# A change to a kernel

A Trainium2 kernel in raw Bass. Each change is traced through the code before it is run; then its result is given, and at the end why.

## The inputs

From the reference program:

~~~python
kernel_name = 'mk_lm_tower_d4_tok_ids256_r4_a9d2ee'
~~~

The reference program's inputs, by name, type and shape:

~~~text
x: int32 [16, 256]
L0_tok_emb: float32 [50257, 64]
L0_tok_W: float32 [64, 64, 9]
L0_tok_b: float32 [64]
L0_attn_Wq: float32 [64, 64]
L0_attn_Wkv: float32 [128, 64]
L0_attn_Wproj: float32 [64, 64]
L0_attn_bproj: float32 [64]
L0_ffn_route_id: int32 [64]
L0_ffn_Wi: float32 [128, 64]
L0_ffn_bi: float32 [128]
L0_ffn_Wr: float32 [2, 16, 128, 128]
L0_ffn_br: float32 [2, 16, 128]
L0_ffn_Ws: float32 [2, 1, 128, 128]
L0_ffn_bs: float32 [2, 1, 128]
L0_ffn_Wo: float32 [64, 128]
L0_ffn_bo: float32 [64]
L1_attn_Wq: float32 [64, 64]
L1_attn_bq: float32 [64]
L1_attn_Wk: float32 [64, 64]
L1_attn_bk: float32 [64]
L1_attn_Wv: float32 [64, 64]
L1_attn_bv: float32 [64]
L1_attn_Wl: float32 [64, 64]
L1_attn_bl: float32 [64]
L1_attn_gamma: float32 [64]
L1_attn_beta: float32 [64]
L1_ffn_gamma: float32 [64]
L1_ffn_beta: float32 [64]
L1_ffn_Wr: float32 [64, 8]
L1_ffn_br: float32 [8]
L1_ffn_W1: float32 [8, 64, 128]
L1_ffn_b1: float32 [8, 128]
L1_ffn_W2: float32 [8, 128, 64]
L1_ffn_b2: float32 [8, 64]
L2_attn_W_Q: float32 [256, 64]
L2_attn_W_K: float32 [64, 64]
L2_attn_W_V: float32 [64, 64]
L2_attn_wq: float32 [4, 64]
L2_attn_wk: float32 [64]
L2_attn_wv: float32 [64]
L2_attn_Wg0: float32 [64, 128]
L2_attn_bg0: float32 [64]
L2_attn_Wg1: float32 [64, 128]
L2_attn_bg1: float32 [64]
L2_attn_Wout: float32 [64, 128]
L2_attn_bout: float32 [64]
L2_ffn_router_w: float32 [8, 64]
L2_ffn_w1: float32 [8, 64, 64]
L2_ffn_b1: float32 [8, 64]
L2_ffn_w2: float32 [8, 64, 64]
L2_ffn_b2: float32 [8, 64]
L3_attn_h0: float32 [64, 64, 1]
L3_attn_numerators: float32 [2, 64, 64, 8]
L3_attn_denumerator: float32 [64, 64, 8]
L3_ffn_attention_mask: float32 [8, 1, 1, 1024]
L3_ffn_wr: float32 [64, 1]
L3_ffn_br: float32 [1]
L3_ffn_w1: float32 [64, 256]
L3_ffn_b1: float32 [256]
L3_ffn_w2: float32 [256, 64]
L3_ffn_b2: float32 [64]
~~~

## The kernel

This version passes the check below. Parts that the changes do not touch are left out, as marked.

~~~python
from contextlib import ExitStack
import concourse.bass as bass
from concourse import mybir
F32 = mybir.dt.float32
BF16 = mybir.dt.bfloat16
I32 = mybir.dt.int32
ALU = mybir.AluOpType
ACT = mybir.ActivationFunctionType
AX = mybir.AxisListType.X
P = 128
B, T, D = 16, 256, 64
CHUNKS = B // 2
U = T // P
G4 = 2 * U
CW = G4 * D
W = 4
ITERS = CHUNKS // W
KS = 9
KC = KS * D // P
EPS = 1e-5
NORM_SEMAPHORES = "norm_halves norm_sums norm_scaled norm_var norm_rstd norm_centred normed"
# ... lines 22 to 28 left out
def chunk_of(H, it, w):
    return H[:, bass.ds(it * (W * CW) + w * CW, CW)]
def groups(ap):
    return ap.rearrange("p (g f) -> p g f", f=D)
def diagonal(ap, n, step, width):
    out = ap[:, 0:n * width].rearrange("p (n k) -> p n k", k=width).copy()
# ... lines 35 to 42 left out
def staircase(engine, stages, depth, then=None):
    def one_round(it, ahead):
        for n in range(W - 1, W - 1 + depth):
# ... lines 46 to 48 left out
            if then:
                then(it, ahead, n)
# ... lines 51 to 55 left out
def rouse(nc, C, bank, count):
    for _ in range(count):
        nc.tensor.transpose(bank[:, 0:P], C["ident"], C["ident"])
def ladder(stages, spacing, then=None):
    for n in range(spacing * (CHUNKS - 1) + max(k for k, _ in stages) + 1):
        for k, stage in stages:
            if n >= k and (n - k) % spacing == 0 and (n - k) // spacing < CHUNKS:
                stage((n - k) // spacing)
        if then:
            then(n)
class NormBuffers:
    def __init__(self, nc, ctx, prefix):
        def buf(name, shape):
            return ctx.enter_context(nc.sbuf_tensor(f"{prefix}_{name}", shape, F32))
        n = W * G4
        self.st = buf("halves", [P, n, 6])
        self.gap, self.mean, self.var, self.rstd = (buf(x, [P, n]) for x in ("gap", "mean", "var", "rstd"))
        self.xc, self.xn = buf("xc", [P, W, G4, D]), buf("xn", [P, W, G4, D])
class Norm:
    def __init__(self, nc, prefix, buffers):
        self.S = semaphores(nc, prefix, NORM_SEMAPHORES)
        self.st, self.gap, self.mean, self.var, self.rstd, self.xc, self.xn = (
            buffers.st, buffers.gap, buffers.mean, buffers.var, buffers.rstd, buffers.xc, buffers.xn)
        self.prepared, self.centre_only = False, False
        self.gain, self.eps = 1.0, EPS
def norm_halves(nc, S, x_of, N, w):
    for g in range(G4):
        ins = nc.vector.bn_stats(N.st[:, w * G4 + g, :], x_of(w)[:, g, :])
    if w == W - 1:
        ins.then_inc(S["norm_halves"], 1)
def norm_stats(nc, v, S, x_of, N, it):
    for w in range(W):
        norm_halves(nc, S, x_of, N, w)
    norm_sums(nc, v, S, N, it)
def norm_sums(nc, v, S, N, it):
    v.wait_ge(S["norm_halves"], it + 1)
    mean_e, mean_o, m2_e, m2_o = (N.st[:, :, k] for k in (1, 4, 2, 5))
    nc.vector.tensor_tensor(N.gap[:], mean_e, mean_o, ALU.subtract).then_inc(S["norm_sums"], 1)
    nc.vector.tensor_tensor(N.mean[:], mean_e, mean_o, ALU.add).then_inc(S["norm_sums"], 1)
    nc.vector.tensor_tensor(N.var[:], m2_e, m2_o, ALU.add).then_inc(S["norm_sums"], 1)
    v.wait_ge(S["norm_sums"], it * 3 + 3)
    nc.vector.tensor_tensor(N.gap[:], N.gap[:], N.gap[:], ALU.mult).then_inc(S["norm_scaled"], 1)
    nc.vector.tensor_scalar(N.mean[:], N.mean[:], 0.5, None, ALU.mult).then_inc(S["norm_scaled"], 1)
    nc.vector.tensor_scalar(N.var[:], N.var[:], N.gain / D, N.eps, ALU.mult, ALU.add).then_inc(S["norm_scaled"], 1)
    v.wait_ge(S["norm_scaled"], it * 3 + 3)
    nc.vector.scalar_tensor_tensor(N.var[:], N.gap[:], N.gain * 0.25, N.var[:], ALU.mult, ALU.add).then_inc(S["norm_var"], 1)
# ... lines 102 to 104 left out
def norm_centre(nc, v, S, x_of, N, xc):
    for w in range(W):
        nc.vector.tensor_tensor(xc[:, w], x_of(w), bcast(N.mean[:, w * G4:(w + 1) * G4], 2, D), ALU.subtract)\
            .then_inc(S["norm_centred"], 1)
def norm_scale(nc, v, S, N, xc, xn, it):
    for w in range(W):
        v.wait_ge(S["norm_centred"], it * W + w + 1)
        v.wait_ge(S["norm_rstd"], it + 1)
        nc.vector.tensor_tensor(xn[:, w], xc[:, w], bcast(N.rstd[:, w * G4:(w + 1) * G4], 2, D), ALU.mult)\
            .then_inc(S["normed"], 1)
def norm_apply(nc, v, S, x_of, N, xc, xn, it):
    norm_centre(nc, v, S, x_of, N, xc)
    norm_scale(nc, v, S, N, xc, xn, it)
def prepare_next(nc, v, H, C, stats, apply):
    N, x_of = C.next_norm, lambda w: groups(chunk_of(H, 0, w))
    N.prepared = True
    if stats:
        norm_stats(nc, v, N.S, x_of, N, 0)
    if apply and N.centre_only:
        norm_centre(nc, v, N.S, x_of, N, N.xc)
    elif apply:
        norm_apply(nc, v, N.S, x_of, N, N.xc, N.xn, 0)
def prepare_next_rstd(nc, pool, C):
    norm_rstd(nc, pool, C.next_norm.S, C, C.next_norm, 0)
def token_convolution(nc, H, PS, C, dram):
    with ExitStack() as ctx:
        S = semaphores(nc, "tok",
                        "const ids windows_read winT_low winT_high winT_ps0 winT_ps1 winT2_low winT2_high "
                        "tailT yT_ps yT y_ps h_new")
        sb = lambda name, shape, dt=F32: ctx.enter_context(nc.sbuf_tensor(name, shape, dt))
        ids = sb("tok_ids", [P, CHUNKS * G4], I32)
        slots = W + 2
        win = sb("tok_windows", [P, slots, G4, KS * D])
        winT = sb("tok_windowsT", [P, W, KC, G4 * P])
        tailT = sb("tok_tailsT", [P, W, U * P])
# ... lines 140 to 145 stand in the diff
        def _(sp):
# ... lines 147 to 157 stand in the diff
            nc.gpsimd.memset(C.minus_half[:], -0.5).then_inc(S["const"], 1)
            pool.wait_ge(S["ids"], 16)
            for c in range(CHUNKS):
                if c >= slots:
                    pool.wait_ge(S["windows_read"], c - slots + 1)
                for g in range(G4):
                    at = c * G4 + g
                    nc.gpsimd.indirect_dma_start(
                        win[:, c % slots, g, :], None, dram["emb"],
                        bass.IndirectOffsetOnAxis(ap=ids[:, at:at + 1], axis=0)).then_inc(gathered[c], 16)
            pool.wait_ge(S["const"], 1)
            prepare_next_rstd(nc, pool, C)
        @block.tensor
        def _(pe):
# ... lines 172 to 250 stand in the diff
        S = semaphores(nc, "lin",
                        "ones qk_ps neg expneg qk ctx_ps cm attn_ps den inv a aT_ps aT proj_ps proj h_new xT_ps xT v_ps "
                        "v1")
        sb = lambda name, shape, dt=F32: ctx.enter_context(nc.sbuf_tensor("lin_" + name, shape, dt))
        N, xc, xn = C.norm, C.norm.xc, C.norm.xn
        S.update(N.S)
        PARTS_OF = P // 8
        WIDE = P + PARTS_OF
        xT = sb("xT", [P, W, U, P])
        neg = sb("neg", [P, W, 2, U * P])
        qk = sb("qk", [P, W, 2, U * P])
        v1 = sb("v1", [P, W, U, WIDE])
        cm = sb("cm", [P, W, WIDE])
        den = sb("den", [P, W, U, PARTS_OF])
        inv = sb("inv", [P, W, U, PARTS_OF])
        a = sb("a", [P, W, U, P])
        aT = sb("aT", [P, W, U, P])
        block = ctx.enter_context(nc.Block())
        hx = lambda it: (lambda w: groups(chunk_of(H, it, w)))
# ... lines 270 to 276 stand in the diff
            if not N.prepared:
                norm_rstd(nc, pool, S, C, N, 0)
            pool.wait_ge(C.sem("early"), C.count("early"))
            for c in range(CHUNKS - 1):
                C.experts.add_shared(pool, nc.gpsimd.tensor_tensor, c)
                C.experts.add_bias(nc, C, c)
                if c == 0:
                    norm_rstd(nc, pool, S, C, N, 1)
            prepare_next_rstd(nc, pool, C)
            C.experts.add_shared(pool, nc.gpsimd.tensor_tensor, CHUNKS - 1)
            C.experts.add_bias(nc, C, CHUNKS - 1)
        @block.vector
        def _(v):
            def negative_parts(c):
                w = c % W
                v.wait_ge(S["qk_ps"], c + 1)
                nc.vector.tensor_scalar(neg[:, w], PS[w][:, 0, :].rearrange("p (a n) -> p a n", a=2),
                                        0.0, None, ALU.min).then_inc(S["neg"], 1)
            def elu(c):
                w = c % W
                v.wait_ge(S["expneg"], c + 1)
                nc.vector.scalar_tensor_tensor(qk[:, w].rearrange("p a n -> p (a n)"), PS[w][:, 0, :], 0.0,
                                               neg[:, w].rearrange("p a n -> p (a n)"), ALU.max, ALU.add)\
                    .then_inc(S["qk"], 1)
            def mask_context(c):
                w = c % W
                v.wait_ge(S["ctx_ps"], c + 1)
                nc.vector.tensor_tensor(cm[:, w], PS[w][:, 1, 0:WIDE], C["lin_mask"], ALU.mult).then_inc(S["cm"], 1)
            def divide(c):
                w = c % W
                v.wait_ge(S["attn_ps"], c + 1)
                nc.vector.tensor_scalar(den[:, w], attended(w)[:, :, P:], 1e-6, None, ALU.max).then_inc(S["den"], 1)
# ... lines 309 to 314 left out
            def add_output(c):
                w = c % W
                v.wait_ge(S["proj_ps"], c + 1)
                y = groups(PS[w][:, 1, 0:CW])
                nc.vector.tensor_tensor(y, y, bcast(C["lin_b"], 1, G4), ALU.add).then_inc(S["proj"], 1)
                v.wait_ge(S["proj"], c + 1)
                x = groups(H[:, c * CW:(c + 1) * CW])
                nc.vector.tensor_tensor(x, x, y, ALU.add).then_inc(S["h_new"], 1)
            def then(n):
                if n == 27:
                    norm_stats(nc, v, S, hx(1), N, 1)
                    norm_centre(nc, v, S, hx(1), N, xc)
                if 75 <= n < 75 + W * 28 and n % 28 == 19:
                    w = (n - 75) // 28
                    v.wait_ge(S["h_new"], w + 1)
                    norm_halves(nc, C.next_norm.S, hx(0), C.next_norm, w)
                if n == 168:
                    v.wait_ge(S["normed"], CHUNKS)
                    norm_sums(nc, v, C.next_norm.S, C.next_norm, 0)
                    C.next_norm.prepared = True
                if n == 252:
                    prepare_next(nc, v, H, C, False, True)
            if not N.prepared:
# ... lines 338 to 340 left out
            nc.vector.tensor_tensor(C.experts.shared[:].rearrange("p (l n) -> p l n", l=2),
                                    C["rff_shared"].rearrange("p (l n) -> p l n", l=2),
                                    bcast(C["ident"], 1, 2), ALU.add).then_inc(C.experts.shared_ready, 1)
            ladder([(34, mask_context), (14, negative_parts), (75, add_output), (22, elu), (54, divide)], 28, then)
            v.wait_ge(S["h_new"], CHUNKS)
        @block.scalar
        def _(act):
            def copy_xT(c):
                w = c % W
                act.wait_ge(S["xT_ps"], c + 1)
                nc.scalar.copy(xT[:, w].rearrange("p u q -> p (u q)"), PS[w][:, 0, 0:U * P]).then_inc(S["xT"], 1)
            def copy_v(c):
                w = c % W
                act.wait_ge(S["v_ps"], c + 1)
                nc.scalar.copy(v1[:, w, :, 0:P], PS[w][:, 1, 0:U * P].rearrange("p (u n) -> p u n", u=U))\
# ... lines 356 to 360 left out
            def copy_aT(c):
                w = c % W
                act.wait_ge(S["aT_ps"], c + 1)
                nc.scalar.copy(aT[:, w].rearrange("p u q -> p (u q)"), PS[w][:, 1, 0:U * P]).then_inc(S["aT"], 1)
            def normalise(c):
# ... lines 366 to 370 left out
                for g in range(G4):
                    at = c * G4 + g
                    ins = nc.scalar.activation(xn[:, c, g], xc[:, c, g], ACT.Identity, scale=N.rstd[:, at:at + 1])
                ins.then_inc(S["normed"], 1)
            ladder([(3, copy_xT), (62, copy_aT), (17, copy_v), (19, exponentials), (78, normalise)], 28)
        @block.tensor
        def _(pe):
            ident = C["ident"]
            pe.wait_ge(C.sem("base"), C.count("base"))
            pe.wait_ge(C.sem("early"), C.count("early"))
            def turn_x(c):
# ... lines 382 to 385 left out
                for u in range(U):
                    ins = nc.tensor.transpose(PS[w][:, 0, u * P:(u + 1) * P],
                                              xn[:, w, 2 * u:2 * u + 2, :].rearrange("p g f -> p (g f)"), ident)
# ... lines 389 to 398 left out
            def values(c):
                w = c % W
                if c >= W:
                    pe.wait_ge(S["h_new"], c - W + 1)
# ... lines 403 to 422 left out
            def turn_attended(c):
                w = c % W
                pe.wait_ge(S["a"], c + 1)
                for u in range(U):
                    ins = nc.tensor.transpose(PS[w][:, 1, u * P:(u + 1) * P], a[:, w, u, :], ident)
# ... lines 428 to 435 left out
            ladder([(0, turn_x), (30, context), (60, turn_attended), (8, queries_keys), (15, values), (73, project),
# ... lines 437 to 439 left out
SEG = 64
SEGS = 2 * T // SEG
RW = 2 * HID + 2
class Experts:
    def __init__(self, nc, ctx, dram):
        self.nc, self.dram, self.routes = nc, dram, {}
        self.route = ctx.enter_context(nc.sbuf_tensor("rff_route", [1, CHUNKS * SEGS], I32))
        self.routed = ctx.enter_context(nc.sbuf_tensor("rff_routed", [P, CHUNKS, SEGS, RW], F32))
# ... lines 448 to 450 left out
        self.bias = ctx.enter_context(nc.sbuf_tensor("rff_bias", [P, CHUNKS, 2, SEGS], F32))
# ... lines 452 to 455 left out
    def read_routes(self, sp, count):
        sp.wait_ge(self.route_loaded, 16)
        for at in range(count):
            self.routes[at] = self.expert_of(sp, at)
    def load_route(self, sp):
        sp.dma_start(self.route[:], self.dram["route"]).then_inc(self.route_loaded, 16)
    def load(self, sp, chunks):
        sp.wait_ge(self.route_loaded, 16)
        for c in chunks:
            for j in range(SEGS):
                at = c * SEGS + j
                e = self.routes.pop(at) if at in self.routes else self.expert_of(sp, at)
                sp.dma_start(self.routed[:, c, j, :], self.dram["routed"][bass.ds(e * P, P), :]).then_inc(self.loaded[c], 16)
    def add_shared(self, engine, add, c):
        engine.wait_ge(self.shared_ready, 1)
        engine.wait_ge(self.loaded[c], 16 * SEGS)
        w = self.routed[:, c, :, 0:2 * HID]
        add(w, w, bcast(self.shared[:], 1, SEGS), ALU.add).then_inc(self.added[c], 1)
    def add_bias(self, nc, C, c):
        nc.gpsimd.tensor_tensor(self.bias[:, c], self.routed[:, c, :, 2 * HID:].rearrange("p j l -> p l j"),
                                bcast(C["rff_bs"], 2, SEGS), ALU.add).then_inc(self.added[c], 1)
def routed_ffn(nc, H, PS, C, dram):
    with ExitStack() as ctx:
        S = semaphores(nc, "rff",
                        "h_new z0_ps z1_ps z0 z1 o_ps xT_ps xT hid_ps h0 h1 h2 oT_ps oT")
        sb = lambda name, shape, dt=F32: ctx.enter_context(nc.sbuf_tensor("rff_" + name, shape, dt))
        N, xc, xn = C.norm, C.norm.xc, C.norm.xn
        S.update(N.S)
        bias = C.experts.bias
# ... lines 485 to 487 left out
        routed = C.experts.routed
        block = ctx.enter_context(nc.Block())
        hx = lambda it: (lambda w: groups(chunk_of(H, it, w)))
        @block.sync
        def _(sp):
            C.load(sp, "m1")
        @block.gpsimd
        def _(pool):
            pool.wait_ge(C.sem("early"), C.count("early"))
            if not N.prepared:
# ... lines 498 to 501 left out
        def _(v):
# ... lines 503 to 506 left out
            def add_biases(it, l):
                for w in range(W):
                    v.wait_ge(C.experts.added[it * W + w], 2)
# ... lines 510 to 514 left out
            def add_outputs(it):
                for w in range(W):
                    v.wait_ge(S["o_ps"], it * W + w + 1)
                    x = hx(it)(w)
                    nc.vector.tensor_tensor(x, x, groups(PS[w][:, 1, 0:CW]), ALU.add).then_inc(S["h_new"], 1)
            if not N.prepared:
                normalise(0)
            norm_stats(nc, v, S, hx(1), N, 1)
            norm_centre(nc, v, S, hx(1), N, xc)
            add_biases(0, 0)
            norm_scale(nc, v, S, N, xc, xn, 1)
            add_biases(0, 1)
            add_outputs(0)
            v.wait_ge(S["h_new"], W)
            prepare_next(nc, v, H, C, True, False)
            next_x = lambda w: groups(chunk_of(H, 0, w))
            norm_centre(nc, v, C.next_norm.S, next_x, C.next_norm, xc)
            add_biases(1, 0)
            norm_scale(nc, v, C.next_norm.S, C.next_norm, xc, xn, 0)
            add_biases(1, 1)
            add_outputs(1)
            v.wait_ge(S["h_new"], CHUNKS)
        @block.scalar
        def _(act):
            act.wait_ge(C.sem("early"), C.count("early"))
            with act.Fori(0, ITERS) as it:
                for w in range(W):
                    act.wait_ge(S["xT_ps"], it * W + w + 1)
                    nc.scalar.copy(xT[:, w], PS[w][:, 0, 0:U * P]).then_inc(S["xT"], 1)
# ... lines 544 to 558 left out
        def _(pe):
            ident = C["ident"]
            first = C["rff_wi"]
            pe.wait_ge(C.sem("early"), C.count("early"))
            for it in range(ITERS):
                for w in range(W):
                    pe.wait_ge(S["normed"], it * W + w + 1)
                    for u in range(U):
                        ins = nc.tensor.transpose(PS[w][:, 0, u * P:(u + 1) * P],
                                                  xn[:, w, 2 * u:2 * u + 2, :].rearrange("p g f -> p (g f)"), ident)
                    ins.then_inc(S["xT_ps"], 1)
                for w in range(W):
                    pe.wait_ge(S["xT"], it * W + w + 1)
                    if it:
                        pe.wait_ge(S["h_new"], (it - 1) * W + w + 1)
# ... lines 574 to 577 left out
                for l in range(2):
                    for w in range(W):
                        pe.wait_ge(S["h0"] if l == 0 else S["h1"], it * W + w + 1)
                        pe.wait_ge(C.experts.added[it * W + w], 2)
                        for j in range(SEGS):
# ... lines 583 to 594 left out
                for w in range(W):
                    pe.wait_ge(C.sem("base"), C.count("base"))
                    pe.wait_ge(S["oT"], it * W + w + 1)
                    for u in range(U):
                        at = slice(u * P, (u + 1) * P)
                        ins = nc.tensor.transpose(PS[w][:, 1, at], oT[:, w, at], ident)
                    ins.then_inc(S["o_ps"], 1)
def batchnorm_attention(nc, H, PS, C, dram):
    with ExitStack() as ctx:
        S = semaphores(nc, "bna",
                        "h_plus_x bn_var bn_rstd v_ps v score_ps top bound probT_ps probT_low inv out_ps "
                        "scaled attn FT no_sum lower_sum halves aggregated sum1_ps sum1_moved sum2 sum2_ps spread_ps "
                        "bn_mean bn_gap bn_spread bn_gain centred y_ps h_new xT_ps xT qk_ps qk prob probT_high aT_ps aT attnT_ps y")
        sb = lambda name, shape, dt=F32: ctx.enter_context(nc.sbuf_tensor("bna_" + name, shape, dt))
        N, xc, xn = C.norm, C.norm.xc, C.norm.xn
# ... lines 610 to 619 left out
        scaled = sb("scaled", [P, W, G4, D])
        attn = sb("attn", [P, W, G4, D])
# ... lines 622 to 626 left out
        both = sb("both", [P, 2])
# ... lines 628 to 630 left out
        hx = lambda it: (lambda w: groups(chunk_of(H, it, w)))
# ... lines 632 to 634 left out
        y_banks = [PS[0][:, 1, 0:CW], PS[1][:, 0, 0:CW], PS[1][:, 1, 0:CW]]
        @block.sync
        def _(sp):
            C.load(sp, "coef")
            C.denominators.load(sp)
        @block.gpsimd
        def _(pool):
# ... lines 642 to 646 left out
            if not N.prepared:
# ... lines 648 to 656 left out
        def _(vec):
            vec.wait_ge(C.sem("early"), C.count("early"))
            def add_bv(it, w):
                vec.wait_ge(S["v_ps"], it * W + w + 1)
                nc.vector.tensor_tensor(v[:, w].rearrange("p u (h f) -> p (u h) f", h=2), groups(PS[w][:, 1, 0:CW]),
                                        bcast(C["bna_bv"], 1, G4), ALU.add).then_inc(S["v"], 1)
# ... lines 663 to 673 left out
            def scale_rows(it, w):
                vec.wait_ge(S["inv"], it * W + w + 1)
                vec.wait_ge(S["out_ps"], it * W + w + 1)
                nc.vector.tensor_tensor(scaled[:, w].rearrange("p (u h) f -> p u h f", u=U),
                                        PS[w][:, 1, 0:CW].rearrange("p (u h f) -> p u h f", u=U, h=2),
                                        bcast(inv[:, w].rearrange("p (h u) -> p u h", h=2), 3, D), ALU.mult)\
                    .then_inc(S["scaled"], 1)
            def add_bl(it, w):
                vec.wait_ge(S["scaled"], it * W + w + 1)
                nc.vector.tensor_tensor(attn[:, w], scaled[:, w], bcast(C["bna_bl"], 1, G4), ALU.add)\
# ... lines 684 to 699 left out
            def then(it, ahead, n):
                if ahead and n == 3:
                    norm_centre(nc, vec, S, hx(it + 1), N, xc)
                if ahead and n == 4:
                    vec.wait_ge(S["h_plus_x"], it * W + W)
                    norm_scale(nc, vec, S, N, xc, xn, it + 1)
            if not N.prepared:
                norm_stats(nc, vec, S, hx(0), N, 0)
                norm_apply(nc, vec, S, hx(0), N, xc, xn, 0)
            staircase(vec, stages, 7, then)
# ... lines 710 to 740 left out
            for c in range(CHUNKS):
                at = slice(c * CW, (c + 1) * CW)
                vec.wait_ge(S["y_ps"], c + 1)
                nc.vector.tensor_tensor(H[:, at], H[:, at], y_banks[c % 3], ALU.add).then_inc(S["h_new"], 1)
                if c + W < CHUNKS:
                    centre_channels(c + W)
                if c == W - 1:
                    vec.wait_ge(S["h_new"], W)
                    prepare_next(nc, vec, H, C, True, False)
            prepare_next(nc, vec, H, C, False, True)
        @block.scalar
        def _(act):
            act.wait_ge(C.sem("early"), C.count("early"))
            def copy_xT(it, w):
                act.wait_ge(S["xT_ps"], it * W + w + 1)
                nc.scalar.copy(xT[:, w], PS[w][:, 0, 0:U * P]).then_inc(S["xT"], 1)
# ... lines 757 to 768 left out
            def copy_probT(it, w):
                act.wait_ge(S["probT_ps"], it * W + w + 1)
                nc.scalar.copy(probT[:, w, 1, :], PS[w][:, 1, :]).then_inc(S["probT_high"], 1)
            def copy_aT(it, w):
                act.wait_ge(S["aT_ps"], it * W + w + 1)
                nc.scalar.copy(aT[:, w], PS[w][:, 0, 0:T]).then_inc(S["aT"], 1)
            def copy_FT(it, w):
                act.wait_ge(S["attnT_ps"], it * W + w + 1)
                nc.scalar.copy(FT[:, bass.ds(it * (W * T) + w * T, T)], PS[w][:, 0, 0:T]).then_inc(S["FT"], 1)
# ... lines 778 to 789 left out
        def _(pe):
            ident = C["ident"]
            pe.wait_ge(C.sem("base"), C.count("base"))
            pe.wait_ge(C.sem("early"), C.count("early"))
            def turn_x(it, w):
# ... lines 795 to 797 left out
                for u in range(U):
                    ins = nc.tensor.transpose(PS[w][:, 0, u * P:(u + 1) * P],
                                              xn[:, w, 2 * u:2 * u + 2, :].rearrange("p g f -> p (g f)"), ident)
# ... lines 801 to 818 left out
            def turn_prob(it, w):
                pe.wait_ge(S["prob"], it * W + w + 1)
                for half in range(2):
                    for kt in range(U):
                        for u in range(U):
                            at = (kt * U + u) * P
                            ins = nc.tensor.transpose(PS[w][:, half, at:at + P],
                                                      prob[:, w, half * U + u, kt * P:(kt + 1) * P], ident)
# ... lines 827 to 842 left out
            def turn_output(it, w):
                pe.wait_ge(S["attn"], it * W + w + 1)
                for u in range(U):
                    ins = nc.tensor.transpose(PS[w][:, 0, u * P:(u + 1) * P],
                                              attn[:, w, 2 * u:2 * u + 2, :].rearrange("p g f -> p (g f)"), ident)
# ... lines 848 to 868 left out
            for c in range(CHUNKS):
# ... lines 870 to 872 left out
                if c >= 3:
                    pe.wait_ge(S["h_new"], c - 2)
                for u in range(U):
                    at = c * T + u * P
                    ins = nc.tensor.transpose(y_banks[c % 3][:, u * P:(u + 1) * P], junk[:, at:at + P], ident)
# ... lines 878 to 880 left out
            rouse(nc, C, PS[0][:, 0, :], 4)
# ... lines 882 to 884 left out
PAIR = 2 * T
NP = CHUNKS // 2
class GateBuffers:
    def __init__(self, sb):
        small, wide = [P, W * G4], [P, W * G4, E8]
# ... lines 890 to 893 left out
class Gating:
    def __init__(self, nc, v, S, prio, t):
        self.nc, self.v, self.S, self.t = nc, v, S, t
        self.prio = bcast(prio, 1, W * G4)
# ... lines 898 to 925 left out
class Plan:
    def __init__(self, stats, apply, turn, copy, logits, gate, parts, expand):
        self.stats, self.apply, self.turn, self.copy, self.logits, self.gate, self.parts, self.expand = (
            stats, apply, turn, copy, logits, gate, parts, expand)
AHEAD = {
    128: Plan(stats=0, apply=2, turn=(5, 7), copy=(6, 8), logits=9, gate=(10, 11, 12), parts=13, expand=(14, 15)),
    64: Plan(stats=0, apply=1, turn=(2, 3), copy=(3, 4), logits=4, gate=(5, 5, 6), parts=6, expand=(7, 7)),
}
def gelu_moe(nc, H, PS, C, dram, pre, hid, again):
# ... lines 935 to 937 left out
    with ExitStack() as ctx:
        S = semaphores(nc, pre,
                       "y_ps h_plus_x h_new gw_read yT b2_split b2 logit_ps exp gate parts parts_zero identb "
                       "gT_ps gT gelu gate_ps gw sel xT_ps xT hid_ps")
        sb = lambda name, shape, dt=F32: ctx.enter_context(nc.sbuf_tensor(f"{pre}_{name}", shape, dt))
        N, xc, xn = C.norm, C.norm.xc, C.norm.xn
# ... lines 944 to 954 left out
        yT = sb("yT", [P, 2, PAIR])
# ... lines 956 to 990 left out
        def _(v):
# ... lines 992 to 1030 left out
            def prepare_piece(k):
                M, x = C.next_norm, lambda w: groups(chunk_of(H, 0, w))
                M.prepared = True
                if k == 0:
                    v.wait_ge(S["h_new"], 2)
# ... lines 1036 to 1044 left out
            def add_output(pair):
# ... lines 1046 to 1049 left out
                nc.vector.tensor_tensor(x, x, y_bank[pair % 2], ALU.add).then_inc(S["h_new"], 1)
            v.wait_ge(C.sem(pre), C.count(pre))
            split(S["b2_split"], 0, C[pre + "_b2"], [b2b[:, k, :] for k in range(PARTS)], b2r)
            nc.vector.tensor_copy(identb[:], C["ident"]).then_inc(S["identb"], 1)
# ... lines 1054 to 1072 left out
            for i, (pair, s) in enumerate(steps):
# ... lines 1074 to 1091 left out
                elif again and i == n_round + plan.stats + SL // 2:
                    v.wait_ge(S["h_new"], 2)
# ... lines 1094 to 1101 left out
            v.wait_ge(S["h_new"], NP)
        @block.scalar
        def _(act):
# ... lines 1105 to 1114 left out
            def copy_output(pair):
                act.wait_ge(S["gw_read"], (pair + 1) * SL)
                nc.scalar.copy(yT[:, pair % 2], y_bank[pair % 2]).then_inc(S["yT"], 1)
            act.wait_ge(C.sem(pre), C.count(pre))
            nc.scalar.copy(sel[:], C[pre + "_sel"]).then_inc(S["sel"], 1)
# ... lines 1120 to 1140 left out
        def _(pe):
            ident = C["ident"]
# ... lines 1143 to 1186 left out
            def output(i):
                pair, s = steps[i]
                y = [y_bank[pair % 2][lane(half)] for half in range(2)]
                if s == 0:
                    if pair >= 2:
                        pe.wait_ge(S["h_new"], pair - 1)
# ... lines 1193 to 1200 left out
            def turn_output(pair):
                pe.wait_ge(S["yT"], pair + 1)
# ... lines 1203 to 1246 left out
            pe.wait_ge(S["h_new"], NP)
# ... lines 1248 to 1261 left out
def window_attention(nc, H, PS, C, dram):
    with ExitStack() as ctx:
        S = semaphores(nc, "win",
# ... lines 1265 to 1268 left out
        N, xc, xn = C.norm, C.norm.xc, C.norm.xn
# ... lines 1270 to 1312 left out
        def _(pool):
            pool.wait_ge(C.sem("win"), C.count("win"))
# ... lines 1315 to 1332 left out
            def add_bias(c):
                pool.wait_ge(S["normed"], c + 1)
                pool.wait_ge(S["mixed"], 2)
                x = x_of(c)
                nc.gpsimd.tensor_tensor(x, x, bcast(obias[:], 1, G4), ALU.add).then_inc(S["biased"], 1)
# ... lines 1338 to 1351 left out
            def then(n):
                if n == 96:
                    norm_rstd(nc, pool, S, C, N, 1)
                if n == 600:
                    prepare_next_rstd(nc, pool, C)
# ... lines 1357 to 1359 left out
        def _(vec):
            vec.wait_ge(C.sem("win"), C.count("win"))
# ... lines 1362 to 1370 left out
            nc.vector.tensor_copy(identb[:], C["ident"]).then_inc(S["masks"], 1)
# ... lines 1372 to 1432 left out
            def add_output(c):
# ... lines 1434 to 1436 left out
                nc.vector.tensor_tensor(x, x, PS[c % W][:, :, 0:U * D].rearrange("p h (u f) -> p u h f", u=U), ALU.add)\
                    .then_inc(S["h_new"], 1)
# ... lines 1439 to 1450 left out
            def then(n):
                if n == 62:
                    norm_stats(nc, vec, S, lambda w: x_of(W + w), N, 1)
                if n == 588:
                    vec.wait_ge(S["h_new"], W)
                    vec.wait_ge(S["xT_ps"], CHUNKS)
                    prepare_next(nc, vec, H, C, True, False)
                if n == 634:
                    prepare_next(nc, vec, H, C, False, True)
                if n in WIN_PIECES:
                    C.denominators.invert(vec, len(M1_PIECES) + WIN_PIECES.index(n))
# ... lines 1462 to 1464 left out
            vec.wait_ge(S["h_new"], CHUNKS)
        @block.scalar
        def _(act):
            act.wait_ge(C.sem("win"), C.count("win"))
            act.wait_ge(S["zeros"], 5)
            def copy_xT(c):
                act.wait_ge(S["xT_ps"], c + 1)
                nc.scalar.copy(xT[:, c % W], PS[c % W][:, 0, 0:T]).then_inc(S["xT"], 1)
# ... lines 1473 to 1483 left out
            def copy_kT(c):
                act.wait_ge(S["kT_ps"], c + 1)
                nc.scalar.copy(kT[:, c % W, WIN:], PS[c % W][:, 0, 0:T]).then_inc(S["kT"], 1)
# ... lines 1487 to 1511 left out
        def _(pe):
            ident = C["ident"]
            wq, wkv = C["win_qkv"][:, 0:HEADS * D], C["win_qkv"][:, HEADS * D:]
            pe.wait_ge(C.sem("win"), C.count("win"))
            def turn_x(c):
# ... lines 1517 to 1520 left out
                if c >= W:
                    pe.wait_ge(S["h_new"], c - W + 1)
# ... lines 1523 to 1621 left out
            def then(n):
                if n == 0:
                    for j in range(HEADS):
                        nc.tensor.matmul(PS[3][:, 0, j * D:(j + 1) * D], C["win_wg"][0:D, j * P:(j + 1) * P],
                                         C["win_wo"][0:D, (j // 2) * D:(j // 2 + 1) * D], start=True, stop=True)
                    nc.tensor.matmul(PS[3][:, 1, 0:D], C["win_bg"], C["win_wo2"], start=True, stop=True)\
                        .then_inc(S["mixed_ps"], 1)
                    pe.wait_ge(S["mixed"], 2)
                    rouse(nc, C, PS[3][:, 1, :], 16)
                if n == 520:
                    pe.wait_ge(S["h_new"], W + 1)
                if n % 4 == 0:
                    if 58 <= n < 228:
                        rouse(nc, C, PS[3][:, 1, :], 5 if n < 115 else 3 if n < 172 else 1)
                    if 520 <= n < 660:
                        rouse(nc, C, PS[0][:, 1, :], 2 if n < 620 else 4)
# ... lines 1638 to 1656 left out
class Denominators:
# ... lines 1658 to 1667 left out
    def load(self, sp):
        sp.dma_start(self.taps[D:P, :], self.dram["rat_taps"][D:P, :]).then_inc(self.loaded, 16)
# ... lines 1670 to 1694 left out
        at = self.inv[:, s, k * P:(k + 1) * P]
# ... lines 1696 to 1700 left out
class Numerators:
# ... lines 1702 to 1706 left out
    def load(self, sp):
        sp.dma_start(self.taps[0:D, :], self.dram["rat_taps"][0:D, :]).then_inc(self.loaded, 16)
def rational_convolution(nc, H, PS, C, dram):
    with ExitStack() as ctx:
        S = semaphores(nc, "rat",
                        "zeros coef_ps terms ht ht_last xf_ps xf nyq nyq_done hf_ps bias hf_re hf_im ends prod_ps prod_even "
                        "prod_odd prodT_ps x1 Y out_ps h_new")
        sb = lambda name, shape, dt=F32: ctx.enter_context(nc.sbuf_tensor("rat_" + name, shape, dt))
        N, xc, xn = C.norm, C.norm.xc, C.norm.xn
# ... lines 1716 to 1722 left out
        at = [D * D]
# ... lines 1724 to 1760 left out
        def _(v):
# ... lines 1762 to 1834 left out
            for k in range(2 * U):
# ... lines 1836 to 1840 left out
                nc.vector.tensor_tensor(x, x, banks[4 + k].rearrange("p (j h c) -> p h c j", h=2, c=W), ALU.add)\
                    .then_inc(S["h_new"], 1)
                if k == 1:
                    v.wait_ge(S["h_new"], 2)
# ... lines 1845 to 1897 left out
        def _(pe):
            ident = C["ident"]
# ... lines 1900 to 1997 left out
def depth_ffn(nc, H, PS, C, dram):
    with ExitStack() as ctx:
        S = semaphores(nc, "dep",
                        "stored h_plus_x wb wn_ps wn compared taken scale y_ps ys h_new xT_ps xT wb_ps hid_ps "
                        "hid yT_ps yT")
        sb = lambda name, shape, dt=F32: ctx.enter_context(nc.sbuf_tensor("dep_" + name, shape, dt))
        N, xc, xn = C.norm, C.norm.xc, C.norm.xn
# ... lines 2005 to 2012 left out
        yT = sb("yT", [P, W, T])
# ... lines 2014 to 2017 left out
        def _(sp):
            ov = C.out.rearrange("(h c) (u p) f -> u h p c f", h=2, u=U)
            hv = H[:].rearrange("p (c u h f) -> p u h c f", c=CHUNKS, u=U, h=2)
            for r in range(ITERS):
                sp.wait_ge(S["h_new"], (r + 1) * W)
# ... lines 2023 to 2040 left out
        def _(v):
# ... lines 2042 to 2074 left out
            for it in range(ITERS):
# ... lines 2076 to 2087 left out
                for w in range(W):
# ... lines 2089 to 2091 left out
                    nc.vector.tensor_tensor(g4(ys[:, w]), g4(groups(PS[w][:, 1, 0:CW])), s, ALU.mult).then_inc(S["ys"], 1)
                for w in range(W):
# ... lines 2094 to 2096 left out
                    nc.vector.tensor_tensor(x, x, ys[:, w], ALU.add).then_inc(S["h_new"], 1)
            v.wait_ge(S["h_new"], CHUNKS)
        @block.scalar
        def _(act):
# ... lines 2101 to 2107 left out
            def copy_yT(it, w):
                act.wait_ge(S["yT_ps"], it * W + w + 1)
                nc.scalar.activation(yT[:, w], PS[w][:, 0, 0:T], ACT.Identity, bias=C["dep_b2"]).then_inc(S["yT"], 1)
            for it in range(ITERS):
                for w in range(W):
                    act.wait_ge(S["xT_ps"], it * W + w + 1)
                    nc.scalar.copy(xT[:, w], PS[w][:, 0, 0:T]).then_inc(S["xT"], 1)
# ... lines 2115 to 2127 left out
        def _(pe):
            ident = C["ident"]
# ... lines 2130 to 2162 left out
            def output(it, w):
# ... lines 2164 to 2169 left out
                ins.then_inc(S["yT_ps"], 1)
            def turn_y(it, w):
                pe.wait_ge(S["yT"], it * W + w + 1)
                for u in range(U):
                    at = slice(u * P, (u + 1) * P)
                    ins = nc.tensor.transpose(PS[w][:, 1, at], yT[:, w, at], ident)
                ins.then_inc(S["y_ps"], 1)
# ... lines 2177 to 2336 left out
        at, where = 0, {}
# ... lines 2338 to 2358 left out
class Packed:
    def __init__(self, nc, ctx, layout, dram):
# ... lines 2361 to 2367 left out
        for group, (width, _) in layout.items():
            if group not in SLOT:
                self.tensors[group] = ctx.enter_context(nc.sbuf_tensor(f"w_{group}", [P, width], F32))[:]
            self.sems[group] = ctx.enter_context(nc.semaphore(f"loaded_{group}"))
    def load(self, sp, group):
        sp.dma_start(self.tensors[group], self.dram["w_" + group]).then_inc(self.sems[group], 16)
# ... lines 2374 to 2383 left out
def tower(nc, dram, layout, out):
    with ExitStack() as ctx:
        H = ctx.enter_context(nc.sbuf_tensor("H", [P, CHUNKS * CW], F32))
        PS = [ctx.enter_context(nc.psum_tensor(f"PS{w}", [P, 2, 512], F32)) for w in range(W)]
        C = Packed(nc, ctx, layout, dram)
        minus_half = ctx.enter_context(nc.sbuf_tensor("minus_half", [P, W * G4], F32))
        C.minus_half = minus_half
        euler = ctx.enter_context(nc.sbuf_tensor("euler", [P, W * G4], F32))
        C.euler = euler
        C.out = out
# ... lines 2394 to 2447 left out
~~~

## The check

Each version is built for the chip and then run in the instruction-level simulator with its race detector on. The run must end, and the outputs must be finite and agree with the reference within bounds. A version can fail by a data race, a semaphore race, a deadlock, NaN or inf, wrong values, a read of memory that it has not written, or a refusal by the build. The simulator fills memory that was never written with NaN and refuses most reads of bytes that still belong to an earlier tile. The race detector takes semaphore waits and drains, with what follows from them, as order. Queue order serves between TensorE's matmuls and transposes, except in the row-tile case below; on another engine it does not order a compute instruction's write after an earlier compute instruction's read, whatever the distance. It also counts as data races, when nothing orders them, two engines on one PSUM bank and 32-partition quadrant, reads included; two matmuls from different row tiles of one tiling mode into one bank and quadrant; and two Pool instructions in which different Q7 cores both read or both write the same 16 partitions, the cores being counted from each operand's start partition. A wait on an engine's compute instruction covers its earlier compute instructions. Most reads of SBUF or PSUM bytes last written under another tensor's name are refused, padding included.

## Change 1, to the kernel above

~~~diff
--- before.py
+++ after.py
@@ -140,6 +140,7 @@
         yT = sb("tok_yT", [P, W, U * P])
         block = ctx.enter_context(nc.Block())
         gathered = [nc.alloc_semaphore(f"tok_gathered{c}") for c in range(CHUNKS)]
+        turned = lambda c, r: PS[2 * (c % 2) + r]
         w_main = C["tok_w"][:, 0:KC * D].rearrange("p (k f) -> p k f", f=D)
         w_tail = C["tok_w"][:, KC * D:]
         @block.sync
@@ -147,11 +148,11 @@
             sp.dma_start(ids[:], dram["ids"]).then_inc(S["ids"], 16)
             C.load(sp, "base")
             C.experts.load_route(sp)
+            C.experts.read_routes(sp, 6 * SEGS)
+            sp.wait_ge(gathered[CHUNKS - 1], 16 * G4)
             C.load(sp, "early")
             C.load(sp, "gate")
-            C.experts.read_routes(sp, 6 * SEGS)
-            sp.wait_ge(gathered[CHUNKS - 1], 16 * G4)
-            C.experts.load(sp, (0, 1))
+            C.experts.load(sp, (0,))
         @block.gpsimd
         def _(pool):
             nc.gpsimd.memset(C.euler[:], 2.718281828459045)
@@ -172,79 +173,96 @@
             ident = C["ident"]
             pe.wait_ge(C.sem("base"), C.count("base"))
             def turn_windows(c, r):
-                w = c % W
                 if r == 0:
                     pe.wait_ge(gathered[c], 16 * G4)
-                    if c >= W:
-                        pe.wait_ge(S["h_new"], c - W + 1)
-                else:
-                    pe.wait_ge(S["winT_low"], c + 1)
-                    pe.wait_ge(S["winT_high"], c + 1)
+                    if c >= 2:
+                        pe.wait_ge(S["yT"], c - 1)
+                elif c >= 2:
+                    pe.wait_ge(S["h_new"], c - 1)
                 for k in range(2):
                     for g in range(G4):
                         at = (2 * r + k) * P
-                        ins = nc.tensor.transpose(PS[w][:, k, g * P:(g + 1) * P], win[:, c % slots, g, at:at + P], ident)
+                        ins = nc.tensor.transpose(turned(c, r)[:, k, g * P:(g + 1) * P], win[:, c % slots, g, at:at + P],
+                                                  ident)
                 ins.then_inc(S["winT_ps0"] if r == 0 else S["winT_ps1"], 1)
             def turn_tails(c):
-                w = c % W
-                pe.wait_ge(S["winT2_low"], c + 1)
-                for u in range(U):
-                    tails = PS[w][:, 0, u * P:(u + 1) * P]
+                pe.wait_ge(S["winT_low"], c + 1)
+                for u in range(U):
+                    tails = turned(c, 0)[:, 0, u * P:(u + 1) * P]
                     nc.tensor.transpose(tails, win[:, c % slots, 2 * u + 1, KC * P - D:], ident)
                     ins = nc.tensor.transpose(tails[0:D], win[:, c % slots, 2 * u, KC * P:], ident)
                 ins.then_inc(S["windows_read"], 1)
             def convolve(c):
                 w = c % W
-                pe.wait_ge(S["winT2_high"], c + 1)
                 odd_even = lambda ap: ap.rearrange("p (u h q) -> p h u q", u=U, h=2)
-                y = [PS[w][h * D:(h + 1) * D, 1, 0:U * P] for h in range(2)]
+                copied = [S["winT_low"], S["winT_high"], S["winT2_low"], S["winT2_high"]]
                 for k in range(KC):
+                    pe.wait_ge(copied[k], c + 1)
                     for h in range(2):
-                        nc.tensor.matmul(y[h], w_main[:, k, :], odd_even(winT[:, w, k, :])[:, h], start=(k == 0),
-                                         stop=False)
+                        nc.tensor.matmul(turned(c, 0)[h * D:(h + 1) * D, 1, 0:U * P], w_main[:, k, :],
+                                         odd_even(winT[:, w, k, :])[:, h], start=(k == 0), stop=False)
                 pe.wait_ge(S["tailT"], c + 1)
-                nc.tensor.matmul(PS[w][:, 1, 0:U * P], w_tail, tailT[:, w], start=False, stop=True).then_inc(S["yT_ps"], 1)
+                nc.tensor.matmul(turned(c, 0)[:, 1, 0:U * P], w_tail, tailT[:, w], start=False, stop=True)\
+                    .then_inc(S["yT_ps"], 1)
             def turn_y(c):
                 w = c % W
                 pe.wait_ge(S["yT"], c + 1)
                 for u in range(U):
                     at = slice(u * P, (u + 1) * P)
-                    ins = nc.tensor.transpose(PS[w][:, 0, at], yT[:, w, at], ident)
+                    ins = nc.tensor.transpose(turned(c, 1)[:, 0, at], yT[:, w, at], ident)
                 ins.then_inc(S["y_ps"], 1)
-            ladder([(34, lambda c: turn_windows(c, 0)), (52, lambda c: turn_windows(c, 1)), (71, turn_tails),
-                    (82, convolve), (117, turn_y)], 22)
+            rouse(nc, C, PS[3][:, 1, :], 20)
+            for c in range(CHUNKS):
+                turn_windows(c, 0)
+                turn_windows(c, 1)
+                if c >= 1:
+                    turn_y(c - 1)
+                turn_tails(c)
+                convolve(c)
+            turn_y(CHUNKS - 1)
         @block.scalar
         def _(act):
             def copy_windows(c, r):
-                w = c % W
                 act.wait_ge(S["winT_ps1"] if r else S["winT_ps0"], c + 1)
-                nc.scalar.copy(winT[:, w, 2 * r + 1, :], PS[w][:, 1, :]).then_inc(S["winT2_high"] if r else S["winT_high"], 1)
+                nc.scalar.copy(winT[:, c % W, 2 * r + 1, :], turned(c, r)[:, 1, :])\
+                    .then_inc(S["winT2_high"] if r else S["winT_high"], 1)
             def copy_tails(c):
                 act.wait_ge(S["windows_read"], c + 1)
-                nc.scalar.copy(tailT[:, c % W], PS[c % W][:, 0, 0:U * P]).then_inc(S["tailT"], 1)
+                nc.scalar.copy(tailT[:, c % W], turned(c, 0)[:, 0, 0:U * P]).then_inc(S["tailT"], 1)
             def copy_y(c):
                 act.wait_ge(S["yT_ps"], c + 1)
-                nc.scalar.copy(yT[:, c % W, :], PS[c % W][:, 1, 0:U * P]).then_inc(S["yT"], 1)
-            ladder([(39, lambda c: copy_windows(c, 0)), (57, lambda c: copy_windows(c, 1)), (74, copy_tails),
-                    (103, copy_y)], 22)
+                nc.scalar.copy(yT[:, c % W, :], turned(c, 0)[:, 1, 0:U * P]).then_inc(S["yT"], 1)
+            for c in range(CHUNKS):
+                copy_windows(c, 0)
+                copy_windows(c, 1)
+                copy_tails(c)
+                copy_y(c)
         @block.vector
         def _(v):
             v.wait_ge(C.sem("base"), C.count("base"))
+            M, first_x = C.next_norm, lambda w: groups(chunk_of(H, 0, w))
+            M.prepared = True
             def copy_windows(c, r):
-                w = c % W
                 v.wait_ge(S["winT_ps1"] if r else S["winT_ps0"], c + 1)
-                nc.vector.tensor_copy(winT[:, w, 2 * r, :], PS[w][:, 0, :]).then_inc(S["winT2_low"] if r else S["winT_low"], 1)
+                nc.vector.tensor_copy(winT[:, c % W, 2 * r, :], turned(c, r)[:, 0, :])\
+                    .then_inc(S["winT2_low"] if r else S["winT_low"], 1)
             def add_bias(c):
                 v.wait_ge(S["y_ps"], c + 1)
-                nc.vector.tensor_tensor(groups(H[:, c * CW:(c + 1) * CW]), groups(PS[c % W][:, 0, 0:CW]),
+                nc.vector.tensor_tensor(groups(H[:, c * CW:(c + 1) * CW]), groups(turned(c, 1)[:, 0, 0:CW]),
                                         bcast(C["tok_b"], 1, G4), ALU.add).then_inc(S["h_new"], 1)
-            def then(n):
-                if n == 215:
-                    v.wait_ge(S["h_new"], W)
-                    prepare_next(nc, v, H, C, True, False)
-                if n == 240:
-                    prepare_next(nc, v, H, C, False, True)
-            ladder([(39, lambda c: copy_windows(c, 0)), (57, lambda c: copy_windows(c, 1)), (119, add_bias)], 22, then)
+            for c in range(CHUNKS):
+                copy_windows(c, 0)
+                copy_windows(c, 1)
+                if c >= 1:
+                    add_bias(c - 1)
+                if 2 <= c < 2 + W:
+                    v.wait_ge(S["h_new"], c - 1)
+                    norm_halves(nc, M.S, first_x, M, c - 2)
+                if c == W + 2:
+                    norm_sums(nc, v, M.S, M, 0)
+                    norm_centre(nc, v, M.S, first_x, M, M.xc)
+            norm_scale(nc, v, M.S, M, M.xc, M.xn, 0)
+            add_bias(CHUNKS - 1)
             v.wait_ge(S["h_new"], CHUNKS)
 def linear_attention(nc, H, PS, C, dram):
     with ExitStack() as ctx:
@@ -270,7 +288,7 @@
         attended = lambda w: PS[w][:, 0, 0:U * WIDE].rearrange("p (u n) -> p u n", u=U)
         @block.sync
         def _(sp):
-            C.experts.load(sp, (2, 3, 4, 5, 6, 7))
+            C.experts.load(sp, (1, 2, 3, 4, 5, 6, 7))
         @block.gpsimd
         def _(pool):
             nc.gpsimd.memset(v1[:, :, :, P:WIDE], 1.0).then_inc(S["ones"], 1)
~~~

### Trace

1. The diff, hunk by hunk.
 - `turned = lambda c, r: PS[2 * (c % 2) + r]`: even c uses PS0 (r=0) and PS1 (r=1), odd c uses PS2 and PS3. Each PS is [P, 2, 512] F32, so index 0 or 1 of dim 1 is one 2 KiB bank.
 - Sync: `read_routes` and the wait on `gathered[7]` move ahead of the "early" and "gate" loads; `experts.load` takes (0,) instead of (0, 1).
 - Tensor: new waits in `turn_windows`, `turn_tails` and `convolve`; the ladder becomes a plain loop; 20 rouse transposes go into PS[3] bank 1.
 - Scalar and vector: the same copies on `turned`, as plain loops. The vector queue interleaves `norm_halves`, `norm_sums`, `norm_centre` and `norm_scale` for the next norm.
 - Linear attention: sync now loads experts 1 to 7.

2. Sync queue. Does the wait `sp.wait_ge(gathered[CHUNKS - 1], 16 * G4)` before "early" close a cycle? Gather 7 needs `windows_read` >= 2, that is `turn_tails(1)`. The tensor queue needs only "base", which is issued earlier, and no printed line of this block waits on "early". Up to gather 7 the pool queue waits on ids and `windows_read`. No cycle arises.

3. Expert loads. `read_routes` fills entries 0 to 47; `load(sp, (0,))` pops 0 to 7, and the later call for chunk 1 pops 8 to 15. `loaded[1]` is still raised 8 times by 16, and `add_shared` waits for 16 * SEGS = 128. The count agrees.

4. Rouse. It writes PS[3] bank 1 after the "base" wait. The next user of PS3 is `turn_windows(1, 1)` on the same engine, and matmuls and transposes there complete in program order. Its readers wait for `winT_ps1` >= 2, which comes later. Nothing is open here.

5. `turn_windows(c, 0)` reusing its bank pair, c=2 on PS0. It waits for `yT` >= 1, so `copy_y(0)` is done, and with it the earlier scalar reads `copy_tails(0)` and `copy_windows(0, 0)`. The vector read of bank 0 signalled `winT_low` >= 1, already awaited in `turn_tails(0)`. For c=7 on PS2 the wait is `yT` >= 6, which is chunk 5, the previous user. Ordered.

6. `turn_windows(c, 1)`, c=2 on PS1. It waits for `h_new` >= 1, so `add_bias(0)` has read bank 0. The two r=1 copies of chunk 0 were awaited by `convolve(0)` at k=2 and k=3. Ordered.

7. `turn_y(c - 1)` writes `turned(c-1, 1)` bank 0. At c=1 that is PS1 bank 0, whose vector reader signalled `winT2_low` >= 1, awaited in `convolve(0)`. Its neighbour `turn_windows(1, 1)` uses PS3. Ordered.

8. `turn_tails(c)` writes `turned(c, 0)` bank 0 after `pe.wait_ge(S["winT_low"], c + 1)`. The vector copy of bank 0 raised that. The scalar engine may still be reading bank 1 at this moment, which is a different bank, so this instruction is safe.

9. `convolve(c)` writes `turned(c, 0)[h * D:(h + 1) * D, 1, 0:U * P]`, bank 1 of the r=0 pair, columns 0 to 255. Who read that bank last? The scalar line `nc.scalar.copy(winT[:, c % W, 2 * r + 1, :], turned(c, r)[:, 1, :])` with r=0, which raises `winT_high`. The loop at k=0 does `pe.wait_ge(copied[0], c + 1)`, and `copied[0]` is `winT_low`, the vector semaphore. `winT_high` is awaited only at k=1, after both k=0 matmuls are issued.

10. Could an earlier wait cover it? For c=0 the tensor queue is: base, gathered[0], six­teen transposes in two rounds with no other wait, `winT_low` >= 1 in `turn_tails`, then `winT_low` >= 1 again, then the k=0 matmul into PS0 bank 1. The vector copy behind `winT_low` itself waited only on `winT_ps0` >= 1 and base. Neither leads back to the scalar `copy_windows(0, 0)`. So the matmul's write and the scalar read of PS0 bank 1, all 128 partitions, have nothing between them.

11. A middle trip, c=3: PS2 bank 1. The waits are the one on `gathered[3]`, `yT` >= 2, `h_new` >= 2, `yT` >= 3 from `turn_y(2)`, and `winT_low` >= 4. `yT` = 3 comes from `copy_y(2)`, which precedes the scalar `copy_windows(3, 0)` in its queue, so it says nothing about it. `h_new` >= 2 comes from `add_bias(1)`. The last trip, c=7, has the same shape with `yT` >= 7 and `winT_low` >= 8. The gap exists in all eight trips.

12. Does the old code show the role of this wait? It placed `winT_high` >= c+1 in `turn_windows(c, 1)` and `winT2_high` before all of `convolve`; both went. The Trainium skill's page "PSUM — Partial Sum Buffer" states that a TensorE write and a ScalarE read on one bank and quadrant at once collide, and asks for a semaphore guard by bank and quadrant. The scalar copy is probably finished by then in typical timing, since other transposes lie between, but the detector counts only waits and drains, and what follows from them, between these two engines.

13. The remaining SBUF reuse. `winT` slot c%4 is rewritten at c+4 after `winT_ps0` >= c+5, which follows `convolve(c)` in the tensor queue. `tailT` is rewritten after `windows_read` >= c+5, also behind `convolve(c)`. `yT` is rewritten after `yT_ps` >= c+5, behind `turn_y(c)`. All three are covered.

14. Vector norm work. At c=2 to 5 it waits for `h_new` >= 1 to 4, then `norm_halves` reads chunks 0 to 3. At c=6, `norm_sums` waits for `norm_halves` >= 1, raised at w=3. `norm_scale` waits for `norm_centred` 1 to 4 and `norm_rstd` >= 1, which the pool raises after its gathers. Gather 7 needs `windows_read` >= 2, long past, so no deadlock. `Norm.__init__` sets `centre_only` to False.

15. Progress of the loops: `turn_windows(c, 1)` needs `add_bias(c-2)`, which the vector queue issues in trip c-1, ahead of its copies for c. `turn_y(c-1)` needs `copy_y(c-1)`, issued by the scalar queue before trip c. The run proceeds.

16. Weighing. The single fault found is the k=0 matmul of `convolve` over a bank that the scalar copy may still be reading, already open in trip 0 on every schedule as far as ordering goes. No build refusal or deadlock shows ahead of it. The forecast is a data race on PS0 bank 1, between TensorE's write and ScalarE's read.

Verdict before the run: it fails with a data race (chance of passing: 4 in 100).

### Result

The version failed with a data race.

~~~text
PsumBankConflict: PSUM bank conflict (core 0): PE WRITE(PS0) and the earlier Activation READ(PS0) both use PSUM bank 1, partitions 0-31, and nothing orders them: the earlier instruction is Activation instruction #1 and engine PE is only synchronized with Activation instructions through #0.
Prior Instruction I-1004 : ACT TensorCopy wait:S[tok_winT_ps0]>=1 out=[dt.float32@tok_windowsT_set+512:[[8192, 128], [1, 512]]] in=[dt.float32@PS0_set+512:[[1024, 128], [1, 512]]]  update:S[tok_winT_high]++1
Current Instruction I-700 :  PE Matmult wait:S[tok_winT_low]>=1 out=[dt.float32@PS0_set+512:[[1024, 64], [1, 256]]] in=[dt.float32@tok_windowsT_set:[[8192, 128], [256, 2], [1, 128]], dt.float32@w_base_set+128:[[576, 128], [1, 64]]] start_tensor_calc=True stop_tensor_calc=False tile_size=(128, 64) tile_position=(0, 0) 
~~~

## Trying a fix

Steps 9 to 11 found it. I-1004, Activation instruction #1, is scalar `copy_windows(0, 0)` reading PS0 bank 1; I-700 is the k=0 matmul, waiting only for `tok_winT_low` >= 1, with Activation known through #0. A repair can await `winT_high` before k=0, in every trip.

~~~diff
--- before.py
+++ after.py
@@ -197,4 +197,5 @@
                 odd_even = lambda ap: ap.rearrange("p (u h q) -> p h u q", u=U, h=2)
                 copied = [S["winT_low"], S["winT_high"], S["winT2_low"], S["winT2_high"]]
+                pe.wait_ge(S["winT_high"], c + 1)
                 for k in range(KC):
                     pe.wait_ge(copied[k], c + 1)
~~~

Waiting for `winT_high` >= c + 1 puts the scalar read of bank 1 before both k=0 matmuls in all eight trips. That copy needs only `winT_ps0` and earlier scalar work, so no cycle forms. The later waits for k=2 and k=3 stay staggered. The other bank reuses, the `yT` and `y_ps` counts and the SBUF slots recount as ordered. What remains is a second fault resting on left-out lines, such as the wait for "early" in linear attention. Chance of passing: 86 in 100.

The patched version passed the check.

The patched version passes the check, which confirms the order in the simulator; it was not run on a chip. The patch cures the fault. It gives up only the unsafe start of the k=0 matmuls during the scalar copy, and makes the k=1 wait in the loop redundant; the waits for k=2 and k=3 stay split. The try's example of "early" rested on left-out lines only in part: in linear attention the waits for it of the pool and tensor queues are printed, and any wait of the vector queue would stand in the left-out lines. The second fault that the try feared did not show.

## Why change 1 failed

The deciding rule is that an operand-ready wait does not by itself free the output bank. It follows from the code and the message. Before the change, `turn_windows(c, 1)` awaited `winT_high` at c + 1 ahead of `convolve(c)`. By the Trainium skill's page "PSUM — Partial Sum Buffer", a colliding read mostly gets wrong data. The matmul could also replace columns 0 to 255 before they are copied. On a chip the results can be wrong when timing lets the matmul start before the copy has ended.

The trace in hindsight. The forecast was right. Steps 9 and 10 decided it, and they hold on this point. In step 12 "both went" holds only of the places of the two waits: the waits themselves moved, since `copied` still holds `winT_high` at k=1 and `winT2_high` at k=3. Its "probably finished by then" is a guess that no run shows. Step 10 leaves out the 20 rouse transposes, which carry no wait. The trace named no second fault, and the patched version keeps the new bank map and plain loops, so the doubts on progress, slot reuse and the moved sync wait are settled for the simulator only.

To carry over. When a single wait before a matmul chain is split into one wait per k, check that the first writes into the output bank are still ordered, directly or through other waits, after every earlier read by another engine of that bank in the quadrants they write, as well as after the k=0 operand is ready.
